# A change to a kernel

A Trainium2 kernel in raw Bass. Each change is traced through the code before it is run; then its result is given, and at the end why.

## The inputs

From the reference program:

~~~python
kernel_name = 'mk_prb_d1_jaxref_r4_5e4d83'
~~~

The reference program's inputs, by name, type and shape:

~~~text
L0_attn_x: float32 [2, 1024, 512]
L0_attn_Wq: float32 [512, 512]
L0_attn_Wk: float32 [512, 512]
L0_attn_Wv: float32 [512, 512]
L0_attn_Wg: float32 [512, 512]
L0_attn_Wo: float32 [512, 512]
L0_attn_gamma: float32 [512]
L0_attn_beta: float32 [512]
L0_ffn_up_kernel: float32 [512, 2048]
L0_ffn_up_bias: float32 [2048]
L0_ffn_down_kernel: float32 [2048, 512]
L0_ffn_down_bias: float32 [512]
~~~

## The kernel

This version passes the check below. Parts that the changes do not touch are left out, as marked.

~~~python
from contextlib import ExitStack
import numpy as np
import concourse.bass as bass
from concourse import mybir
from concourse.alu_op_type import AluOpType as ALU
F32 = mybir.dt.float32
F16 = mybir.dt.float16
BF16 = mybir.dt.bfloat16
I32 = mybir.dt.int32
U16 = mybir.dt.uint16
U8 = mybir.dt.uint8
ACT = mybir.ActivationFunctionType
AX = mybir.AxisListType
P = 128
B, L, D, H = 2, 1024, 512, 16
HD = D // H
F = 4 * D
DT, FT = D // P, F // P
HPT = P // HD
C = 32
TB = 256
TG = B * TB
G = L // TB
NT = TG // P
NCH, CB = TG // C, TB // C
EPS = 1e-5
WS = 1024.0
LEAST = 2.0 ** -28
QB = 32
QW = 1024
EXPONENT = 0x7F800000
LEAST_EXPONENT = float(int(np.float32(1e-30).view(np.int32)) & EXPONENT)
PARTS = {"Ad": 2, "Al": 4, "U": 2, "Y": 4}
LARGE = [("W", j) for j in range(NT)] + [("up", 0)]
# ... lines 35 to 37 left out
AFTER = [("C0", 0, 0)] + [(kind, dt, p) for kind, dts in (
# ... lines 39 to 57 left out
START = 3
OUTPUTS_FROM = START + 22
MAIN = schedule()
OF_FFN = ("W", "up", "dn")
BANK_TURN = [(kind, dt) for kind, dt, part in MAIN if kind in PARTS and part == 0]
QUANTISE_AT = {("C0", 0): 2, ("Ad", 1): 1, ("C1", 0): 1, ("Al", 1): 1, ("Al", 3): 1, ("S", 0): 3}
FIRST = 0
DVE_STEPS = 67
def whole(kind, part):
    return part == PARTS.get(kind, 1) - 1
def first(g):
    return isinstance(g, int) and g == FIRST
class Tally:
    def __init__(self, sem):
        self.sem, self.base, self.n = sem, 0, 0
    def at(self, base):
        self.base, self.n = base, 0
    def mark(self, instruction):
        self.n += 1
        instruction.then_inc(self.sem, 1)
    def now(self):
        return self.base + self.n
class Steps:
    def __init__(self):
        self.next = 0
    def run(self, step, n):
        for _ in range(n):
            step(self.next)
            self.next += 1
def layer_kernel(nc, x, Wq, Wk, Wv, Wg, Wo, gamma, beta, w_up, b_up, w_dn, b_dn, ident, masks, out):
    with ExitStack() as ctx:
        def sb(name, shape, dt):
            return ctx.enter_context(nc.sbuf_tensor(name, shape, dt))
        def sem(name):
            return ctx.enter_context(nc.semaphore(name))
# ... lines 93 to 100 left out
        idf = sb("idf", [P, P], F32)
# ... lines 102 to 112 left out
        xnT = sb("xnT", [P, 2, DT, TG], F16)
        xpT = sb("xpT", [P, 2, DT, TG], F16)
        ynT = sb("ynT", [P, 2, DT, TG], F16)
        q = sb("q", [P, DT, TG], F32)
        k = sb("k", [P, DT, TG], F32)
        pre = sb("pre", [P, DT, TG], F32)
        V = sb("V", [P, DT, TG], F32)
        A = sb("A", [P, DT, NCH, C], F32)
        S = sb("S", [P, DT, B, CB + 1, HD], F32)
        Stmp = sb("Stmp", [P, DT, B, HD], F32)
        suf = sb("suf", [P, 2 * TG], F32)
        Qd = sb("Qd", [P, 2, TG], F32)
        Kd = sb("Kd", [P, 2, TG], F32)
        Q8 = sb("Q8", [P, 2, TG // 2], F32)
        K8 = sb("K8", [P, 2, TG], F32)
        Q16 = sb("Q16", [P, 2, TG // 2], F32)
        K16 = sb("K16", [P, 2, TG], F32)
        KT = sb("KT", [P, 2, TG], F32)
        hid = sb("hid", [P, 2, TG], F32)
        hh = sb("hh", [P, 2, 2, TG], F16)
        qst = ynT[:].rearrange("p h a b -> p h (a b)").bitcast(F32)
        qy = hid[:].rearrange("p a b -> p (a b)")
        qm = hh[:].rearrange("p f h b -> p f (h b)").bitcast(BF16)
        qsign = xr[:].bitcast(BF16)
        qabs = xpT[:, 0, 0:2, :].rearrange("p a b -> p (a b)").bitcast(BF16)
        qsmall = xpT[:, 0, 2:4, :].rearrange("p a b -> p (a b)").bitcast(BF16)
        qblk = sb("qblk", [P, 4, QW // QB], F32)
        idb = sb("idb", [P, P], BF16)
        acc = [ctx.enter_context(nc.psum_tensor(f"acc{j}", [P, D], F32)) for j in range(4)]
        two = [ctx.enter_context(nc.psum_tensor(f"two{j}", [P, D], F32)) for j in range(2)]
        gla = [ctx.enter_context(nc.psum_tensor(f"gla{j}", [P, D], F32)) for j in range(2)]
# ... lines 144 to 162 left out
        q_y = sem("q_y")
# ... lines 164 to 176 left out
        hl_T = sem("hl_T")
        hl_out = sem("hl_out")
        y_T = sem("y_T")
        proj = sem("proj")
        proj_out = sem("proj_out")
        v_out = sem("v_out")
        carry = sem("carry")
# ... lines 184 to 195 left out
        y_out = sem("y_out")
# ... lines 197 to 203 left out
        comb = sem("comb")
# ... lines 205 to 208 left out
        SLICES = [("up", t, s) for t in range(DT) for s in range(F // QW)] + [("dn", 0, s) for s in range(FT * D // QW)]
        def tile_of(dram, g, j):
            return dram[:, j // (NT // B), bass.ds(g, 1), j % (NT // B), :].rearrange("p a d -> p (a d)")
        def ln_index(kind, g):
            if kind == "y":
                return 2 * g + 2
            return 2 * g - 1
        def transposed_index(n):
            return n - 1 if isinstance(n, int) and n == 2 * G else n
        def bank_of(kind, dt):
            return gla[BANK_TURN.index((kind, dt)) % 2]
        def wait_apart(engine, *waits):
            waits = [(s, n if isinstance(n, int) else engine.to_reg(n)) for s, n in waits]
            engine.wait_ge(c_in, 96)
            for s, n in waits:
                engine.wait_ge(s, n)
        block = ctx.enter_context(nc.Block())
        @block.sync
        def _(sp):
            def load_x(g):
                for b in range(B):
                    sp.dma_start(nat[:, b * 2:b * 2 + 2, :],
                                 x_g[:, b, bass.ds(g, 1), :, :].rearrange("p a j d -> p (a j) d")).then_inc(x_in, 16)
            stages = [pre, k, q, V, A]
            load_x(0)
            sp.dma_start(idf[:], ident).then_inc(c_in, 16)
            sp.dma_start(Q8[:, 0, 0:64], masks).then_inc(c_in, 16)
            sp.dma_start(gam[:], gamma.rearrange("(t p) -> p t", p=P), allow_slow_non_contiguous=True).then_inc(c_in, 16)
            sp.dma_start(bet[:], beta.rearrange("(t p) -> p t", p=P), allow_slow_non_contiguous=True).then_inc(c_in, 16)
            sp.dma_start(bup[:], b_up.rearrange("(t p) -> p t", p=P), allow_slow_non_contiguous=True).then_inc(c_in, 16)
            sp.dma_start(row[:], b_dn.rearrange("(a d) -> a d", a=1).to_broadcast([P, D])).then_inc(c_in, 16)
            def load_slice(n):
                kind, t, s = SLICES[n]
                src = up_v[t, s] if kind == "up" else dn_v[s]
                dst = qst[:, n % 2, :] if kind == "up" else qst[:, n % 2, :].rearrange("p (u n) -> p u n", n=D)
                sp.dma_start(dst, src).then_inc(q_in[n % 2], 16)
            for m, w in enumerate((Wg, Wk, Wq, Wv, Wo)):
                dst = stages[m][:] if m < 4 else A[:].rearrange("p a b c -> p a (b c)")
                sp.dma_start(dst, w.rearrange("(t p) n -> p t n", p=P)).then_inc(w_in[m], 16)
                if m in (1, 2):
                    load_slice(m - 1)
            sp.wait_ge(ln_lo, 4)
            load_x(1)
            for n in range(2, len(SLICES)):
                sp.wait_ge(q_T, n - 1)
                load_slice(n)
            sp.wait_ge(hl_out, 4)
            sp.wait_ge(q_ready, len(SLICES))
            sp.dma_start(xpT[:], xnT[:]).then_inc(xp_copied, 16)
            def outputs(g, more):
                for j in range(NT):
                    sp.wait_ge(comb, 4 * (g - 1) + j + 1)
                    sp.dma_start(tile_of(out_g, g - 1, j), xr[:, j % 2, :]).then_inc(out_done[j % 2], 16)
                    if j < 2:
                        sp.wait_ge(out_done[j], 32 * (g - 1) + 16)
                        sp.dma_start(xr[:, j, :], tile_of(x_g, g - 1, j + 2)).then_inc(res_in[j], 16)
                for j in range(2):
                    sp.wait_ge(out_done[j], 32 * g)
                    if more:
                        sp.dma_start(xr[:, j, :], tile_of(x_g, g, j)).then_inc(res_in[j], 16)
            for j in range(2):
                sp.dma_start(xr[:, j, :], tile_of(x_g, 0, j)).then_inc(res_in[j], 16)
            with sp.Fori(1, G) as g:
                sp.wait_ge(ln_lo, 4 * (2 * g + 1))
                load_x((g + 1) % G)
                sp.wait_ge(up_mm, 16 * g)
                sp.dma_start(xpT[:], xnT[:]).then_inc(xp_copied, 16)
                outputs(g, True)
            outputs(G, False)
        @block.gpsimd
        def _(pool):
            nc.gpsimd.memset(eps[:], EPS).then_inc(p_ready, 1)
            nc.gpsimd.memset(half[:], -0.5).then_inc(p_ready, 1)
            def low_halves(n):
                for j in range(NT):
                    pool.wait_ge(ln_hi, 4 * n + j + 1)
                    nc.gpsimd.tensor_tensor(hl[:, j, 1, :], nat[:, j, :], hl[:, j, 0, :], ALU.subtract).then_inc(ln_lo, 1)
            def layer_norm(n, low=True):
                pool.wait_ge(ln_stat, 4 * n + 4)
                nc.gpsimd.tensor_tensor(ve[:], mv[:, :, 1], eps[:], ALU.add).then_inc(ln_ve, 1)
                pool.wait_ge(ln_ve, n + 1)
                nc.gpsimd.tensor_tensor(rstd[:], ve[:], half[:], ALU.pow).then_inc(ln_rstd, 1)
                if low:
                    low_halves(n)
            def residual(g, j):
                pool.wait_ge(res_in[j % 2], 32 * (g - 1) + 16 * (j // 2) + 16)
                nc.gpsimd.tensor_tensor(xr[:, j % 2, :], xr[:, j % 2, :], row[:], ALU.add).then_inc(res_ok, 1)
            def quantise(i):
                if i >= len(SLICES):
                    return
                pool.wait_ge(q_abs, i + 1)
                pool.wait_ge(q_m, i + 1)
                if i:
                    pool.wait_ge(q_code, i)
                nc.gpsimd.tensor_scalar(qsmall, qabs, 0.5, None, ALU.is_ge).then_inc(q_small, 1)
                nc.gpsimd.tensor_scalar(qabs, qabs, 1.5, -2.0, ALU.is_ge, ALU.add).then_inc(q_small, 1)
                pool.wait_ge(q_small, 3 * i + 2)
                nc.gpsimd.tensor_tensor(qsmall, qsmall, qabs, ALU.add).then_inc(q_small, 1)
            def main(g, ffn, rec):
                if ffn:
                    layer_norm(ln_index("y", g - 1))
                    for j in range(2):
                        residual(g, j)
                if first(g):
                    for _ in range(DT):
                        steps.run(quantise, 1)
                for kind, i, part in MAIN:
                    if kind == "up" and ffn:
                        n = FT * (g - 1) + i
                        pool.wait_ge(h_hi, n + 1)
                        if i >= 2:
                            pool.wait_ge(dn_mm, (FT - 1) * (g - 1) + i - 1)
                        nc.gpsimd.tensor_tensor(hh[:, i % 2, 1, :], hid[:, i % 2, :], hh[:, i % 2, 0, :],
                                                ALU.subtract).then_inc(h_lo, 1)
                    if kind == "X0" and rec:
                        layer_norm(ln_index("x", g + 1), low=False)
                    if kind == "X1" and rec:
                        low_halves(ln_index("x", g + 1))
                    if first(g) and whole(kind, part):
                        steps.run(quantise, QUANTISE_AT.get((kind, i), 0))
                if ffn:
                    for j in range(2, NT):
                        residual(g, j)
            steps = Steps()
            pool.wait_ge(p_ready, 2)
            layer_norm(0)
            for m in range(5):
                steps.run(quantise, 1)
            pool.wait_ge(row_ok, 1)
            main(FIRST, False, True)
            with pool.Fori(1, G) as g:
                main(g, True, True)
            main(G, True, False)
        @block.scalar
        def _(act):
            def transposed(n, dst, j):
                act.wait_ge(hl_T, 4 * transposed_index(n) + j + 1)
                src = two[j % 2][:].bitcast(F16).rearrange("p (h t c) -> p h t c", h=2, t=DT)
                nc.scalar.activation(dst[:, :, :, j * P:(j + 1) * P], src, ACT.Copy).then_inc(hl_out, 1)
            def quantise(i):
                if i < len(SLICES):
                    cut = qy.bitcast(BF16).rearrange("p (n two) -> p n two", two=2)[:, :, 1]
                    act.wait_ge(q_y, i + 1)
                    if i:
                        act.wait_ge(q_small, 3 * i)
                    nc.scalar.activation(qabs, cut, ACT.Abs).then_inc(q_abs, 1)
                    if i >= 2:
                        act.wait_ge(q_code, i - 1)
                    nc.scalar.activation(qsign[:, i % 2, :], cut, ACT.Sign).then_inc(q_sign, 1)
                if i >= 2:
                    kind, t, s = SLICES[i - 2]
                    dst = (wup[:, t, s * QW:(s + 1) * QW] if kind == "up" else
                           wdn[:, s * (QW // D):(s + 1) * (QW // D), :].rearrange("p a b -> p (a b)"))
                    act.wait_ge(q_TT, i - 1)
                    nc.scalar.activation(dst, back, ACT.Copy).then_inc(q_ready, 1)
            def main(g, ffn, rec):
                if rec:
                    if not first(g):
                        act.wait_ge(xp_copied, 16 * g)
                    for j in range(NT):
                        transposed(0 if first(g) else ln_index("x", g), xnT, j)
                    if ffn:
                        act.wait_ge(y_T, 4 * g)
                    for dt in range(DT):
                        n = 16 * g + 4 * dt
                        act.wait_ge(proj, n + 1)
                        nc.scalar.activation(pre[:, dt, :], proj_bank[0][:], ACT.Sigmoid, scale=1.0 / WS).then_inc(proj_out, 1)
                        act.wait_ge(proj, n + 2)
                        nc.scalar.activation(k[:, dt, :], proj_bank[1][:], ACT.Copy, scale=1.0 / WS).then_inc(proj_out, 1)
                        act.wait_ge(proj, n + 3)
                        nc.scalar.activation(q[:, dt, :], proj_bank[2][:], ACT.Copy,
                                             scale=HD ** -0.5 / WS / WS).then_inc(proj_out, 1)
                        if first(g):
                            steps.run(quantise, 1)
                if ffn:
                    for j in range(NT):
                        transposed(ln_index("y", g - 1), ynT, j)
                for kind, i, part in MAIN:
                    if kind == "up" and ffn:
                        n = FT * (g - 1) + i
                        act.wait_ge(up_mm, n + 1)
                        if i >= 2:
                            act.wait_ge(h_lo, n - 1)
                        nc.scalar.activation(hid[:, i % 2, :], two[i % 2][:], ACT.Gelu_apprx_tanh,
                                             bias=bup[:, i:i + 1]).then_inc(h_f, 1)
                        act.wait_ge(h_f, n + 1)
                        if i >= 2:
                            act.wait_ge(dn_mm, (FT - 1) * (g - 1) + i - 1)
                        nc.scalar.activation(hh[:, i % 2, 0, :], hid[:, i % 2, :], ACT.Copy).then_inc(h_hi, 1)
                    if kind == "U" and whole(kind, part) and rec:
                        act.wait_ge(u_mm, 4 * g + i + 1)
                        if ffn and i == 0:
                            act.wait_ge(carry, g)
                        nc.scalar.activation(S[:, i, :, 1:, :],
                                             bank_of("U", i)[:].rearrange("p (b c v) -> p b c v", b=B, c=CB),
                                             ACT.Copy).then_inc(u_out, 1)
                    if kind == "Y" and whole(kind, part) and rec:
                        act.wait_ge(y_mm, 4 * g + i + 1)
                        nc.scalar.activation(pre[:, i, :], bank_of("Y", i)[:], ACT.Copy).then_inc(y_out, 1)
                    if first(g) and whole(kind, part):
                        steps.run(quantise, QUANTISE_AT.get((kind, i), 0))
            steps = Steps()
            act.wait_ge(c_ready, 1)
            for m in range(5):
                for t in range(DT):
                    n = DT * m + t
                    act.wait_ge(w_T, n + 1)
                    bank = proj_bank[n % 4]
                    if m == 4:
                        if t >= 2:
                            act.wait_ge(row_mm, t - 1)
                        nc.scalar.activation(Kd[:, :, :].rearrange("p a b -> p (a b)")[:, (t % 2) * D:(t % 2 + 1) * D],
                                             bank[:], ACT.Copy).then_inc(wo_copy, 1)
                        nc.scalar.activation(woT[:, 0, t, :], bank[:], ACT.Identity,
                                             scale=gam[:, t:t + 1]).then_inc(w_hi, 1)
                    else:
                        nc.scalar.activation(wT[:, m, 0, t, :], bank[:], ACT.Copy, scale=WS).then_inc(w_hi, 1)
                steps.run(quantise, 1)
            main(FIRST, False, True)
# ... lines 428 to 431 left out
        def _(dve):
            chain = Tally(dve_step)
            def link(instruction):
                chain.mark(instruction)
                dve.wait_ge(dve_step, chain.now())
            def statistics(n, src, ready, count):
                for j in range(NT):
                    dve.wait_ge(ready, count(j))
                    chain.mark(nc.vector.bn_stats(st[:, j, :], src(j)))
                    wait_apart(dve, (dve_step, chain.now()))
                    nc.vector.bn_aggr(mv[:, j, :], st[:, j, :]).then_inc(ln_stat, 1)
            def normalise(n, src):
                dve.wait_ge(ln_rstd, n + 1)
                for j in range(NT):
                    nc.vector.tensor_scalar(nat[:, j, :], src(j), mv[:, j, 0:1], rstd[:, j:j + 1],
                                            ALU.subtract, ALU.mult).then_inc(ln_norm, 1)
                for j in range(NT):
                    dve.wait_ge(ln_norm, 4 * n + j + 1)
                    nc.vector.tensor_copy(hl[:, j, 0, :], nat[:, j, :]).then_inc(ln_hi, 1)
            def v_transposed(g, dt):
                dve.wait_ge(proj, 16 * g + 4 * dt + 4)
                nc.vector.transpose(V[:, dt, :], proj_bank[3][:]).then_inc(v_out, 1)
            def of(t, hf):
                return t[:, 2 * hf:2 * hf + 2, :].rearrange("p a b -> p (a b)")
            def blocks(ap, c):
                return ap.rearrange("p (n c) -> p n c", c=c)
            def double(hf, c):
                p, s = blocks(of(pre, hf), 2 * c), blocks(suf[:], 2 * c)
                n = 2 * TG // (2 * c)
                link(nc.vector.tensor_tensor(s[:, :, 0:c], s[:, :, 0:c],
                                             p[:, :, 2 * c - 1:2 * c].to_broadcast([P, n, c]), ALU.mult))
                link(nc.vector.tensor_tensor(p[:, :, c:2 * c], p[:, :, c:2 * c],
                                             p[:, :, c - 1:c].to_broadcast([P, n, c]), ALU.mult))
            def decays(g, hf):
                dve.wait_ge(proj_out, 12 * g + 6 * hf + 6)
                a = of(pre, hf)
                link(nc.vector.tensor_scalar(a, a, LEAST, None, ALU.max))
                pairs, s2 = blocks(a, 2), blocks(suf[:], 2)
                chain.mark(nc.vector.memset(s2[:, :, 1:2], 1.0))
                link(nc.vector.tensor_copy(s2[:, :, 0:1], pairs[:, :, 1:2]))
                link(nc.vector.tensor_tensor(pairs[:, :, 1:2], pairs[:, :, 1:2], pairs[:, :, 0:1], ALU.mult))
                double(hf, 2)
            def in_block(g, hf):
                if hf:
                    dve.wait_ge(a_d, 4 * g + 2)
                p, s = blocks(of(pre, hf), 8), blocks(suf[:], 8)
                qv, kv = blocks(of(q, hf), 8), blocks(of(k, hf), 8)
                qd, kd = (blocks(t[:].rearrange("p a b -> p (a b)"), 8) for t in (Qd, Kd))
                chain.mark(nc.vector.reciprocal(qd[:, :, 0:4], s[:, :, 0:4]))
                chain.mark(nc.vector.reciprocal(kd[:, :, 4:8], p[:, :, 4:8]))
                chain.mark(nc.vector.tensor_tensor(qd[:, :, 4:8], qv[:, :, 4:8], p[:, :, 4:8], ALU.mult))
                link(nc.vector.tensor_tensor(kd[:, :, 0:4], kv[:, :, 0:4], s[:, :, 0:4], ALU.mult))
                chain.mark(nc.vector.tensor_tensor(qd[:, :, 0:4], qd[:, :, 0:4], qv[:, :, 0:4], ALU.mult))
                nc.vector.tensor_tensor(kd[:, :, 4:8], kd[:, :, 4:8], kv[:, :, 4:8], ALU.mult).then_inc(qk_d, 1)
            def level(g, hf, c, Ql, Kl):
                if hf and c == 8:
                    dve.wait_ge(a_l, 4 * g + 2)
                n = 2 * TG // (2 * c)
                p, s = blocks(of(pre, hf), 2 * c), blocks(suf[:], 2 * c)
                qv, kv = blocks(of(q, hf), 2 * c), blocks(of(k, hf), 2 * c)
                ql = Ql[:].rearrange("p a (n c) -> p (a n) c", c=c)
                kl = blocks(Kl[:].rearrange("p a b -> p (a b)"), 2 * c)
                chain.mark(nc.vector.tensor_tensor(ql, qv[:, :, c:2 * c], p[:, :, c:2 * c], ALU.mult))
                nc.vector.tensor_tensor(kl[:, :, 0:c], kv[:, :, 0:c], s[:, :, 0:c], ALU.mult).then_inc(qk_l, 1)
            def whole_chunk(g, hf):
                chain.mark(nc.vector.tensor_tensor(of(q, hf), of(q, hf), of(pre, hf), ALU.mult))
                nc.vector.tensor_tensor(of(k, hf), of(k, hf), suf[:], ALU.mult).then_inc(qk_c, 1)
                dve.wait_ge(qk_c, 2 * g + hf + 1)
                if hf:
                    dve.wait_ge(u_mm, 4 * g + 2)
                nc.vector.transpose(KT[:].rearrange("p a b -> p (a b)"), of(k, hf)).then_inc(k_T, 1)
            def rest_of_chain(g, hf):
                double(hf, 4)
                level(g, hf, 8, Q8, K8)
                double(hf, 8)
                level(g, hf, 16, Q16, K16)
                double(hf, 16)
                whole_chunk(g, hf)
            def spread(m, lo, dims):
                return m[:, None, lo:lo + dims]
            def weights_out_in_block(g, dt):
                wait_apart(dve, (a_d, 4 * g + dt + 1))
                nc.vector.copy_predicated(A[:, dt, :, :], msk[:, 0:32].unsqueeze(1).to_broadcast([P, NCH, C]),
                                          bank_of("Ad", dt)[:].rearrange("p (c t) -> p c t", t=C)).then_inc(a_d_out, 1)
            def weights_out_levels(g, dt):
                wait_apart(dve, (a_l, 4 * g + dt + 1), (a_d_out, 4 * g + dt + 1))
                src = bank_of("Al", dt)
                to = A[:, dt, :, :].rearrange("p c (h u e) -> p c h u e", h=2, u=2)[:, :, :, 1, :]
                chain.mark(nc.vector.copy_predicated(
                    to, msk[:, 32:48].rearrange("p (h e) -> p h e", h=2).unsqueeze(1).to_broadcast([P, NCH, 2, 8]),
                    src[:, 0:TG // 2].rearrange("p (c h e) -> p c h e", h=2, e=8)))
                wait_apart(dve, (dve_step, chain.now()))
                nc.vector.copy_predicated(A[:, dt, :, 16:32], msk[:, 48:64].unsqueeze(1).to_broadcast([P, NCH, 16]),
                                          src[:, TG // 2:TG].rearrange("p (c t) -> p c t", t=16)).then_inc(a_l_out, 1)
            def states(g):
                dve.wait_ge(u_out, 4 * g + 4)
                dec = pre[:].rearrange("p a (b c t) -> p a b c t", b=B, c=CB)
                for c in range(CB):
                    d = dec[:, :, :, c, C - 1:C].to_broadcast([P, DT, B, HD])
                    link(nc.vector.tensor_tensor(Stmp[:], S[:, :, :, c, :], d, ALU.mult))
                    add = nc.vector.tensor_tensor(S[:, :, :, c + 1, :], S[:, :, :, c + 1, :], Stmp[:], ALU.add)
                    if c < CB - 1:
                        link(add)
                    else:
                        add.then_inc(s_ok, 1)
            def combine(g, j):
                dve.wait_ge(acc_ok, 4 * (g - 1) + j + 1)
                dve.wait_ge(res_ok, 4 * (g - 1) + j + 1)
                nc.vector.scalar_tensor_tensor(xr[:, j % 2, :], acc[j][:], 1.0 / WS, xr[:, j % 2, :],
                                               ALU.mult, ALU.add).then_inc(comb, 1)
            def quantise(i):
                nb = QW // QB
                def blk(ap):
                    return ap.rearrange("p (n b) -> p n b", b=QB)
                if i < len(SLICES):
                    kind, t, s = SLICES[i]
                    amax, inv, scl = qblk[:, 0, :], qblk[:, 1, :], qblk[:, 2 + i % 2, :]
                    dve.wait_ge(q_T, i + 1)
                    up = 0 if kind == "up" else 10
                    for h in range(2):
                        r = slice(h * nb // 2, (h + 1) * nb // 2)
                        chain.mark(nc.vector.tensor_reduce(amax[:, r], blk(acc[h][:]), AX.X, ALU.max,
                                                           apply_absolute_value=True))
                    dve.wait_ge(dve_step, chain.now())
                    e = amax.bitcast(I32)
                    link(nc.vector.tensor_scalar(e, e, EXPONENT, None, ALU.bitwise_and))
                    link(nc.vector.tensor_scalar(scl.bitcast(I32), e, LEAST_EXPONENT, float((up - 3) << 23), ALU.max, ALU.add))
                    link(nc.vector.tensor_scalar(inv.bitcast(I32), scl.bitcast(I32), -1.0, float((254 + up) << 23), ALU.mult, ALU.add))
                    if i:
                        dve.wait_ge(q_sign, i)
                    for h in range(2):
                        r = slice(h * nb // 2, (h + 1) * nb // 2)
                        y = nc.vector.tensor_tensor(blk(qy[:, h * D:(h + 1) * D]), blk(acc[h][:]),
                                                    inv[:, r].unsqueeze(2).to_broadcast([P, nb // 2, QB]), ALU.mult)
                        if h:
                            y.then_inc(q_y, 1)
                if 1 <= i <= len(SLICES):
                    n = i - 1
                    m = qm[:, n % 2, :]
                    scl = qblk[:, 2 + n % 2, :].bitcast(BF16).rearrange("p (n two) -> p n two", two=2)[:, :, 1:2]
                    dve.wait_ge(q_small, 3 * n + 3)
                    link(nc.vector.tensor_tensor(m, m, qsmall, ALU.add))
                    link(nc.vector.tensor_tensor(blk(m), blk(m), scl.to_broadcast([P, nb, QB]), ALU.mult))
                    dve.wait_ge(q_sign, n + 1)
                    nc.vector.tensor_tensor(m, m, qsign[:, n % 2, :], ALU.mult).then_inc(q_code, 1)
                if i < len(SLICES):
                    m = qm[:, i % 2, :]
                    dve.wait_ge(q_abs, i + 1)
                    if i >= 2:
                        dve.wait_ge(q_TT, i - 1)
                    link(nc.vector.tensor_scalar(m, qabs, 2.0, 12.0, ALU.max, ALU.min))
                    bits = m.bitcast(U16)
                    link(nc.vector.tensor_scalar(bits, bits, 32.0, None, ALU.add))
                    nc.vector.tensor_scalar(bits, bits, 0xFFC0, None, ALU.bitwise_and).then_inc(q_m, 1)
                    dve.wait_ge(q_m, i + 1)
            def main(g, ffn, rec):
                y_src = lambda j: acc[j][:]
                if ffn:
                    n = ln_index("y", g - 1)
                    statistics(n, y_src, y_T, lambda j: 4 * (g - 1) + j + 1)
                    dve.wait_ge(hl_T, 4 * transposed_index(n))
                    normalise(n, y_src)
                if rec:
                    if ffn:
                        nc.vector.tensor_copy(S[:, :, :, 0, :], S[:, :, :, CB, :]).then_inc(carry, 1)
                    more = 1 if first(g) else 0
                    v_transposed(g, 0)
                    steps.run(quantise, more)
                    v_transposed(g, 1)
                    steps.run(quantise, more)
                    decays(g, 0)
                    v_transposed(g, 2)
                    steps.run(quantise, more)
                    in_block(g, 0)
                    v_transposed(g, 3)
                    steps.run(quantise, more)
                    rest_of_chain(g, 0)
                for kind, i, part in MAIN:
                    if rec and whole(kind, part):
                        if kind == "C0":
                            decays(g, 1)
                        if kind == "C1":
                            in_block(g, 1)
                        if kind == "C2":
                            rest_of_chain(g, 1)
                        if kind == "Ad":
                            weights_out_in_block(g, i)
                        if kind == "Al":
                            weights_out_levels(g, i)
                        if kind == "X0":
                            n = ln_index("x", g + 1)
                            statistics(n, lambda j: nat[:, j, :], x_in, lambda j: 32 * (g + 2))
                            dve.wait_ge(hl_T, 4 * transposed_index(n))
                            normalise(n, lambda j: nat[:, j, :])
                        if kind == "S":
                            states(g)
                    if (kind, i) == ("dn", FT - 1) and ffn:
                        for j in range(NT):
                            combine(g, j)
                    if first(g) and whole(kind, part):
                        steps.run(quantise, QUANTISE_AT.get((kind, i), 0))
            steps = Steps()
            dve.wait_ge(c_in, 96)
            chain.mark(nc.vector.tensor_copy(idb[:], idf[:]))
            chain.mark(nc.vector.tensor_copy(idh[:], idf[:]))
            chain.mark(nc.vector.tensor_copy(msk[:], Q8[:, 0, 0:64]))
            chain.mark(nc.vector.memset(K8[:], 0.0))
            chain.mark(nc.vector.memset(K16[:], 0.0))
            chain.mark(nc.vector.memset(S[:, :, :, 0, :], 0.0))
            link(nc.vector.tensor_copy(Qd[:].rearrange("p a b -> p (a b)")[:, 0:DT * P].rearrange("p (t c) -> p t c", c=P),
                                       bet[:].unsqueeze(2).to_broadcast([P, DT, P])))
            nc.vector.tensor_scalar(gam[:], gam[:], WS, None, ALU.mult).then_inc(c_ready, 1)
            statistics(0, lambda j: nat[:, j, :], x_in, lambda j: 32)
            normalise(0, lambda j: nat[:, j, :])
            dve.wait_ge(c_ready, 1)
            for m in range(5):
                for t in range(DT):
                    dve.wait_ge(w_hi, DT * m + t + 1)
                    bank = proj_bank[(DT * m + t) % 4]
                    dst, hi, s = ((woT[:, 1, t, :], woT[:, 0, t, :], gam[:, t:t + 1]) if m == 4 else
                                  (wT[:, m, 1, t, :], wT[:, m, 0, t, :], WS))
                    nc.vector.scalar_tensor_tensor(dst, bank[:], s, hi, ALU.mult, ALU.subtract).then_inc(w_lo, 1)
                steps.run(quantise, 1)
            dve.wait_ge(row_mm, DT)
            nc.vector.tensor_tensor(row[:], row[:], acc[2][:], ALU.add).then_inc(row_ok, 1)
            dve.wait_ge(w_T, 5 * DT)
            link(nc.vector.memset(A[:], 0.0))
            main(FIRST, False, True)
            before = chain.now()
            with dve.Fori(1, G) as g:
                chain.at(before + (g - 1) * DVE_STEPS)
                main(g, True, True)
                assert chain.n == DVE_STEPS, chain.n
            chain.at(before + (G - 1) * DVE_STEPS)
            main(G, True, False)
        @block.tensor
        def _(pe):
            def halves_T(n, j):
                pe.wait_ge(ln_lo, 4 * n + j + 1)
                if j >= 2:
                    pe.wait_ge(hl_out, 4 * transposed_index(n) + j - 1)
                bank = two[j % 2][:].bitcast(F16).rearrange("p (h t c) -> p h t c", h=2, t=DT)
                for h in range(2):
                    for t in range(DT):
                        last = nc.tensor.transpose(bank[:, h, t, :], hl[:, j, h, t * P:(t + 1) * P], idh[:])
                last.then_inc(hl_T, 1)
            def project(g, dt):
                for m in range(4):
                    if dt and m < 3:
                        pe.wait_ge(proj_out, 12 * g + 3 * (dt - 1) + m + 1)
                    if dt and m == 3:
                        pe.wait_ge(v_out, 4 * g + dt)
                    for t in range(DT):
                        w = wT[:, m, :, t, dt * P:(dt + 1) * P]
                        for a, b in ((0, 0), (0, 1), (1, 0)):
                            last = nc.tensor.matmul(proj_bank[m][:], w[:, a, :], xnT[:, b, t, :],
                                                    start=(t == 0 and (a, b) == (0, 0)), stop=(t == DT - 1 and a == 1))
                    last.then_inc(proj, 1)
            def up(g, f):
                n = FT * (g - 1) + f
                if f >= 2:
                    pe.wait_ge(h_f, n - 1)
                for t in range(DT):
                    for b in range(2):
                        last = nc.tensor.matmul(two[f % 2][:], wup[:, t, f * P:(f + 1) * P], xpT[:, b, t, :],
                                                start=(t == 0 and b == 0), stop=(t == DT - 1 and b == 1))
                last.then_inc(up_mm, 1)
            def down(g, f):
                pe.wait_ge(h_lo, FT * (g - 1) + f + 1)
                for j in range(NT):
                    for b in range(2):
                        last = nc.tensor.matmul(acc[j][:], hh[:, f % 2, b, j * P:(j + 1) * P], wdn[:, f, :],
                                                start=False, stop=(f == FT - 1 and b == 1))
                    if f == FT - 1:
                        last.then_inc(acc_ok, 1)
                if f < FT - 1:
                    last.then_inc(dn_mm, 1)
            def output_projection(g, j):
                for t in range(DT):
                    for a, b in ((0, 0), (0, 1), (1, 0)):
                        nc.tensor.matmul(acc[j][:], ynT[:, a, t, j * P:(j + 1) * P], woT[:, b, t, :],
                                         start=(t == 0 and (a, b) == (0, 0)), stop=False)
            def turn(g, kind, dt):
                n = BANK_TURN.index((kind, dt))
                if n < 2:
                    return []
                k2, d2 = BANK_TURN[n - 2]
                return [({"Ad": a_d_out, "Al": a_l_out, "U": u_out, "Y": y_out}[k2], 4 * g + d2 + 1)]
            def tiles(dst, lhsT, rhs, start=True, stop=True):
                for i in range(HPT):
                    r = slice(HD * i, HD * (i + 1))
                    last = nc.tensor.matmul(dst[r], lhsT[r], rhs[r], start=start, stop=stop)
                return last
            def chunks_of(kind, part):
                n = NCH // PARTS[kind]
                return range(n * part, n * (part + 1))
            def weights_in_block(g, dt, part):
                if part == 0:
                    wait_apart(pe, *turn(g, "Ad", dt), (qk_d, 2 * g + dt // 2 + 1))
                for c in chunks_of("Ad", part):
                    r = slice(C * c, C * (c + 1))
                    last = tiles(bank_of("Ad", dt)[:, r], Kd[:, dt % 2, r], Qd[:, dt % 2, r])
                if whole("Ad", part):
                    last.then_inc(a_d, 1)
            def weights_levels(g, dt, part):
                l, bank = dt % 2, bank_of("Al", dt)
                if part == 0:
                    wait_apart(pe, *turn(g, "Al", dt), (qk_l, 4 * g + 2 * (dt // 2) + 2))
                for c in chunks_of("Al", part):
                    r, h = slice(C * c, C * (c + 1)), slice(16 * c, 16 * (c + 1))
                    tiles(bank[:, h], K8[:, l, r], Q8[:, l, h])
                    last = tiles(bank[:, TG // 2 + 16 * c:TG // 2 + 16 * (c + 1)], K16[:, l, r], Q16[:, l, h])
                if whole("Al", part):
                    last.then_inc(a_l, 1)
            def chunk_states(g, dt, part):
                if part == 0:
                    wait_apart(pe, *turn(g, "U", dt), (k_T, 2 * g + dt // 2 + 1), (v_out, 4 * g + dt + 1))
                for c in chunks_of("U", part):
                    r = slice(C * c, C * (c + 1))
                    last = tiles(bank_of("U", dt)[:, r], KT[:, dt % 2, r], V[:, dt, r])
                if whole("U", part):
                    last.then_inc(u_mm, 1)
            def outputs(g, dt, part):
                if part == 0:
                    wait_apart(pe, *turn(g, "Y", dt), (a_l_out, 4 * g + dt + 1), (s_ok, g + 1))
                for c in chunks_of("Y", part):
                    r = slice(C * c, C * (c + 1))
                    tiles(bank_of("Y", dt)[:, r], V[:, dt, r], A[:, dt, c, :], True, False)
                    last = tiles(bank_of("Y", dt)[:, r], S[:, dt, c // CB, c % CB, :], q[:, dt, r], False, True)
                if whole("Y", part):
                    last.then_inc(y_mm, 1)
            def quantise(i):
                if i < len(SLICES):
                    pe.wait_ge(q_in[i % 2], 16 * (i // 2 + 1))
                    if i:
                        pe.wait_ge(q_y, i)
                    for b in range(QW // P):
                        last = nc.tensor.transpose(acc[b // 4][:, (b % 4) * P:(b % 4 + 1) * P],
                                                   qst[:, i % 2, b * P:(b + 1) * P], idf[:])
                    last.then_inc(q_T, 1)
                if i >= 2:
                    pe.wait_ge(q_code, i - 1)
                    if i >= 3:
                        pe.wait_ge(q_ready, i - 2)
                    for b in range(QW // P):
                        last = nc.tensor.transpose(back[:, b * P:(b + 1) * P], qm[:, i % 2, b * P:(b + 1) * P], idb[:])
                    last.then_inc(q_TT, 1)
            def main(g, ffn, rec):
                if rec:
                    for j in range(NT):
                        halves_T(0 if first(g) else ln_index("x", g), j)
                if ffn:
                    for j in range(NT):
                        pe.wait_ge(y_out, 4 * g)
                        for t in range(DT):
                            last = nc.tensor.transpose(acc[j][:, t * P:(t + 1) * P], pre[:, t, j * P:(j + 1) * P], idf[:])
                        last.then_inc(y_T, 1)
                if rec:
                    pe.wait_ge(hl_out, (4 if first(g) else 4 * ln_index("x", g) + 4))
                    for dt in range(DT):
                        project(g, dt)
                        if first(g):
                            steps.run(quantise, 1)
                    pe.wait_ge(proj_out, 12 * g + 12)
                    pe.wait_ge(v_out, 4 * g + 4)
                if ffn:
                    n = ln_index("y", g - 1)
                    for j in range(NT):
                        halves_T(n, j)
                if ffn:
                    pe.wait_ge(hl_out, 4 * transposed_index(ln_index("y", g - 1)) + 4)
                    pe.wait_ge(xp_copied, 16 * g)
                    pe.wait_ge(q_ready, len(SLICES))
                for kind, i, part in MAIN:
                    if ffn and kind == "W":
                        output_projection(g, i)
                    if ffn and kind == "up":
                        up(g, i)
                    if ffn and kind == "dn":
                        down(g, i)
                    if rec and kind == "Ad":
                        weights_in_block(g, i, part)
                    if rec and kind == "Al":
                        weights_levels(g, i, part)
                    if rec and kind == "U":
                        chunk_states(g, i, part)
                    if rec and kind == "Y":
                        outputs(g, i, part)
                    if first(g) and whole(kind, part):
                        steps.run(quantise, QUANTISE_AT.get((kind, i), 0))
                if ffn and rec:
                    pe.wait_ge(comb, 4 * g)
            steps = Steps()
            pe.wait_ge(c_in, 96)
            for m in range(5):
                pe.wait_ge(w_in[m], 16)
                stage = (pre, k, q, V, A)[m]
                for t in range(DT):
                    n = DT * m + t
                    if n >= 4:
                        pe.wait_ge(w_lo, n - 3)
                    bank = proj_bank[n % 4]
                    for o in range(DT):
                        src = stage[:, o, t * P:(t + 1) * P] if m < 4 else stage[:, o, :, :].rearrange("p a b -> p (a b)")[:, t * P:(t + 1) * P]
                        last = nc.tensor.transpose(bank[:, o * P:(o + 1) * P], src, idf[:])
                    last.then_inc(w_T, 1)
                    if m == 4:
                        pe.wait_ge(wo_copy, t + 1)
                        mm = nc.tensor.matmul(acc[2][:], Qd[:].rearrange("p a b -> p (a b)")[:, t * P:(t + 1) * P],
                                              Kd[:].rearrange("p a b -> p (a b)")[:, (t % 2) * D:(t % 2 + 1) * D],
                                              start=(t == 0), stop=(t == DT - 1))
                        mm.then_inc(row_mm, 1)
                steps.run(quantise, 1)
            pe.wait_ge(w_lo, 5 * DT)
            main(FIRST, False, True)
            with pe.Fori(1, G) as g:
                main(g, True, True)
            main(G, True, False)
_INS = ["L0_attn_x", "L0_attn_Wq", "L0_attn_Wk", "L0_attn_Wv", "L0_attn_Wg", "L0_attn_Wo", "L0_attn_gamma",
        "L0_attn_beta", "L0_ffn_up_kernel", "L0_ffn_up_bias", "L0_ffn_down_kernel", "L0_ffn_down_bias"]
def constants():
    s = np.arange(P)[:, None] % C
    t, u = np.arange(C)[None, :], np.arange(16)[None, :]
    in_block = (s // 8 == t // 8) & (s <= t)
    t8 = 16 * (u // 8) + 8 + u % 8
    level8 = (s // 16 == t8 // 16) & (s % 16 < 8)
    level16 = (s < 16) & (u >= 0)
    return np.eye(P, dtype=np.float32), np.concatenate([in_block, level8, level16], axis=1).astype(np.float32)
def kernel(**inputs):
# ... lines 861 to 868 left out
    for name, a in named:
        arrays[f"in_{name}_dram"] = a
        args.append(nc.dram_tensor(f"in_{name}_dram", a.shape, _mybir.dt.from_np(a.dtype), kind="ExternalInput").ap())
    out = nc.dram_tensor("out_0_dram", (B, L, D), _mybir.dt.float32, kind="ExternalOutput").ap()
# ... lines 873 to 876 left out
~~~

## The check

Each version is built for the chip and then run in the instruction-level simulator with its race detector on. The run must end, and the outputs must be finite and agree with the reference within bounds. A version can fail by a data race, a semaphore race, a deadlock, NaN or inf, wrong values, a read of memory that it has not written, or a refusal by the build. The simulator fills memory that was never written with NaN and refuses most reads of bytes that still belong to an earlier tile. The race detector takes semaphore waits and drains, with what follows from them, as order. Queue order serves between TensorE's matmuls and transposes, except in the row-tile case below; on another engine it does not order a compute instruction's write after an earlier compute instruction's read, whatever the distance. It also counts as data races, when nothing orders them, two engines on one PSUM bank and 32-partition quadrant, reads included; two matmuls from different row tiles of one tiling mode into one bank and quadrant; and two Pool instructions in which different Q7 cores both read or both write the same 16 partitions, the cores being counted from each operand's start partition. A wait on an engine's compute instruction covers its earlier compute instructions. Most reads of SBUF or PSUM bytes last written under another tensor's name are refused, padding included.

## Change 1, to the kernel above

~~~diff
--- before.py
+++ after.py
@@ -124,9 +124,9 @@
         Qd = sb("Qd", [P, 2, TG], F32)
         Kd = sb("Kd", [P, 2, TG], F32)
         Q8 = sb("Q8", [P, 2, TG // 2], F32)
-        K8 = sb("K8", [P, 2, TG], F32)
         Q16 = sb("Q16", [P, 2, TG // 2], F32)
-        K16 = sb("K16", [P, 2, TG], F32)
+        K8_16 = sb("K8_16", [P, DT, TG], F32)
+        K8, K16, y = K8_16[:, 0:2, :], K8_16[:, 2:4, :], K8_16
         KT = sb("KT", [P, 2, TG], F32)
         hid = sb("hid", [P, 2, TG], F32)
         hh = sb("hh", [P, 2, 2, TG], F16)
@@ -341,9 +341,9 @@
             main(G, True, False)
         @block.scalar
         def _(act):
-            def transposed(n, dst, j):
+            def transposed(n, dst, j, bank):
                 act.wait_ge(hl_T, 4 * transposed_index(n) + j + 1)
-                src = two[j % 2][:].bitcast(F16).rearrange("p (h t c) -> p h t c", h=2, t=DT)
+                src = bank[:].bitcast(F16).rearrange("p (h t c) -> p h t c", h=2, t=DT)
                 nc.scalar.activation(dst[:, :, :, j * P:(j + 1) * P], src, ACT.Copy).then_inc(hl_out, 1)
             def quantise(i):
                 if i < len(SLICES):
@@ -366,10 +366,11 @@
                     if not first(g):
                         act.wait_ge(xp_copied, 16 * g)
                     for j in range(NT):
-                        transposed(0 if first(g) else ln_index("x", g), xnT, j)
-                    if ffn:
-                        act.wait_ge(y_T, 4 * g)
+                        transposed(0 if first(g) else ln_index("x", g), xnT, j, two[j % 2])
                     for dt in range(DT):
+                        if dt == DT - 1 and ffn:
+                            for j in range(NT):
+                                transposed(ln_index("y", g - 1), ynT, j, acc[j])
                         n = 16 * g + 4 * dt
                         act.wait_ge(proj, n + 1)
                         nc.scalar.activation(pre[:, dt, :], proj_bank[0][:], ACT.Sigmoid, scale=1.0 / WS).then_inc(proj_out, 1)
@@ -380,9 +381,9 @@
                                              scale=HD ** -0.5 / WS / WS).then_inc(proj_out, 1)
                         if first(g):
                             steps.run(quantise, 1)
-                if ffn:
+                if not rec:
                     for j in range(NT):
-                        transposed(ln_index("y", g - 1), ynT, j)
+                        transposed(ln_index("y", g - 1), ynT, j, acc[j])
                 for kind, i, part in MAIN:
                     if kind == "up" and ffn:
                         n = FT * (g - 1) + i
@@ -404,7 +405,7 @@
                                              ACT.Copy).then_inc(u_out, 1)
                     if kind == "Y" and whole(kind, part) and rec:
                         act.wait_ge(y_mm, 4 * g + i + 1)
-                        nc.scalar.activation(pre[:, i, :], bank_of("Y", i)[:], ACT.Copy).then_inc(y_out, 1)
+                        nc.scalar.activation(y[:, i, :], bank_of("Y", i)[:], ACT.Copy).then_inc(y_out, 1)
                     if first(g) and whole(kind, part):
                         steps.run(quantise, QUANTISE_AT.get((kind, i), 0))
             steps = Steps()
@@ -490,7 +491,7 @@
                 p, s = blocks(of(pre, hf), 2 * c), blocks(suf[:], 2 * c)
                 qv, kv = blocks(of(q, hf), 2 * c), blocks(of(k, hf), 2 * c)
                 ql = Ql[:].rearrange("p a (n c) -> p (a n) c", c=c)
-                kl = blocks(Kl[:].rearrange("p a b -> p (a b)"), 2 * c)
+                kl = blocks(Kl.rearrange("p a b -> p (a b)"), 2 * c)
                 chain.mark(nc.vector.tensor_tensor(ql, qv[:, :, c:2 * c], p[:, :, c:2 * c], ALU.mult))
                 nc.vector.tensor_tensor(kl[:, :, 0:c], kv[:, :, 0:c], s[:, :, 0:c], ALU.mult).then_inc(qk_l, 1)
             def whole_chunk(g, hf):
@@ -561,10 +562,10 @@
                         dve.wait_ge(q_sign, i)
                     for h in range(2):
                         r = slice(h * nb // 2, (h + 1) * nb // 2)
-                        y = nc.vector.tensor_tensor(blk(qy[:, h * D:(h + 1) * D]), blk(acc[h][:]),
+                        scaled = nc.vector.tensor_tensor(blk(qy[:, h * D:(h + 1) * D]), blk(acc[h][:]),
                                                     inv[:, r].unsqueeze(2).to_broadcast([P, nb // 2, QB]), ALU.mult)
                         if h:
-                            y.then_inc(q_y, 1)
+                            scaled.then_inc(q_y, 1)
                 if 1 <= i <= len(SLICES):
                     n = i - 1
                     m = qm[:, n % 2, :]
@@ -585,17 +586,17 @@
                     nc.vector.tensor_scalar(bits, bits, 0xFFC0, None, ALU.bitwise_and).then_inc(q_m, 1)
                     dve.wait_ge(q_m, i + 1)
             def main(g, ffn, rec):
-                y_src = lambda j: acc[j][:]
+                if rec:
+                    v_transposed(g, 0)
+                    if ffn:
+                        nc.vector.tensor_copy(S[:, :, :, 0, :], S[:, :, :, CB, :]).then_inc(carry, 1)
                 if ffn:
                     n = ln_index("y", g - 1)
-                    statistics(n, y_src, y_T, lambda j: 4 * (g - 1) + j + 1)
+                    statistics(n, lambda j: acc[j][:], y_T, lambda j: 4 * (g - 1) + j + 1)
                     dve.wait_ge(hl_T, 4 * transposed_index(n))
-                    normalise(n, y_src)
+                    normalise(n, lambda j: acc[j][:])
                 if rec:
-                    if ffn:
-                        nc.vector.tensor_copy(S[:, :, :, 0, :], S[:, :, :, CB, :]).then_inc(carry, 1)
                     more = 1 if first(g) else 0
-                    v_transposed(g, 0)
                     steps.run(quantise, more)
                     v_transposed(g, 1)
                     steps.run(quantise, more)
@@ -635,8 +636,8 @@
             chain.mark(nc.vector.tensor_copy(idb[:], idf[:]))
             chain.mark(nc.vector.tensor_copy(idh[:], idf[:]))
             chain.mark(nc.vector.tensor_copy(msk[:], Q8[:, 0, 0:64]))
-            chain.mark(nc.vector.memset(K8[:], 0.0))
-            chain.mark(nc.vector.memset(K16[:], 0.0))
+            chain.mark(nc.vector.memset(K8, 0.0))
+            chain.mark(nc.vector.memset(K16, 0.0))
             chain.mark(nc.vector.memset(S[:, :, :, 0, :], 0.0))
             link(nc.vector.tensor_copy(Qd[:].rearrange("p a b -> p (a b)")[:, 0:DT * P].rearrange("p (t c) -> p t c", c=P),
                                        bet[:].unsqueeze(2).to_broadcast([P, DT, P])))
@@ -666,11 +667,9 @@
             main(G, True, False)
         @block.tensor
         def _(pe):
-            def halves_T(n, j):
+            def halves_T(n, j, bank):
                 pe.wait_ge(ln_lo, 4 * n + j + 1)
-                if j >= 2:
-                    pe.wait_ge(hl_out, 4 * transposed_index(n) + j - 1)
-                bank = two[j % 2][:].bitcast(F16).rearrange("p (h t c) -> p h t c", h=2, t=DT)
+                bank = bank[:].bitcast(F16).rearrange("p (h t c) -> p h t c", h=2, t=DT)
                 for h in range(2):
                     for t in range(DT):
                         last = nc.tensor.transpose(bank[:, h, t, :], hl[:, j, h, t * P:(t + 1) * P], idh[:])
@@ -776,28 +775,42 @@
                     for b in range(QW // P):
                         last = nc.tensor.transpose(back[:, b * P:(b + 1) * P], qm[:, i % 2, b * P:(b + 1) * P], idb[:])
                     last.then_inc(q_TT, 1)
+            def y_transposed(g):
+                pe.wait_ge(y_out, 4 * g)
+                for j in range(NT):
+                    for t in range(DT):
+                        last = nc.tensor.transpose(acc[j][:, t * P:(t + 1) * P], y[:, t, j * P:(j + 1) * P], idf[:])
+                    last.then_inc(y_T, 1)
             def main(g, ffn, rec):
                 if rec:
+                    n = 0 if first(g) else ln_index("x", g)
                     for j in range(NT):
-                        halves_T(0 if first(g) else ln_index("x", g), j)
+                        if j >= 2:
+                            pe.wait_ge(hl_out, 4 * n + j - 1)
+                        halves_T(n, j, two[j % 2])
+                    pe.wait_ge(hl_out, 4 * n + 4)
+                    project(g, 0)
+                    if first(g):
+                        steps.run(quantise, 1)
                 if ffn:
-                    for j in range(NT):
-                        pe.wait_ge(y_out, 4 * g)
-                        for t in range(DT):
-                            last = nc.tensor.transpose(acc[j][:, t * P:(t + 1) * P], pre[:, t, j * P:(j + 1) * P], idf[:])
-                        last.then_inc(y_T, 1)
+                    if rec:
+                        pe.wait_ge(v_out, 4 * g + 1)
+                    else:
+                        pe.wait_ge(comb, 4 * (g - 1))
+                    y_transposed(g)
                 if rec:
-                    pe.wait_ge(hl_out, (4 if first(g) else 4 * ln_index("x", g) + 4))
-                    for dt in range(DT):
+                    for dt in range(1, DT):
+                        if dt == DT - 1 and ffn:
+                            for j in range(NT):
+                                halves_T(ln_index("y", g - 1), j, acc[j])
                         project(g, dt)
                         if first(g):
                             steps.run(quantise, 1)
                     pe.wait_ge(proj_out, 12 * g + 12)
                     pe.wait_ge(v_out, 4 * g + 4)
-                if ffn:
-                    n = ln_index("y", g - 1)
+                else:
                     for j in range(NT):
-                        halves_T(n, j)
+                        halves_T(ln_index("y", g - 1), j, acc[j])
                 if ffn:
                     pe.wait_ge(hl_out, 4 * transposed_index(ln_index("y", g - 1)) + 4)
                     pe.wait_ge(xp_copied, 16 * g)
@@ -819,8 +832,6 @@
                         outputs(g, i, part)
                     if first(g) and whole(kind, part):
                         steps.run(quantise, QUANTISE_AT.get((kind, i), 0))
-                if ffn and rec:
-                    pe.wait_ge(comb, 4 * g)
             steps = Steps()
             pe.wait_ge(c_in, 96)
             for m in range(5):
~~~

### Trace

**Step 1. Hunks in order.**
- SBUF: `K8`, `K16` become slices of `K8_16` [P, 4, TG] F32, and `y` names the whole of it. The byte total is unchanged.
- ACT `transposed` takes its PSUM bank as an argument.
- ACT `main`: the `y_T` wait is gone. The y transposes are drained from `acc[j]` before dt 3, or alone when `not rec`.
- ACT "Y" copies go to `y` instead of `pre`.
- DVE `level`: `Kl.rearrange` without `[:]`. In `quantise` a local is renamed `scaled`.
- DVE `main`: `v_transposed(g, 0)` comes first, then the carry copy, then the y statistics.
- Memsets take `K8`, `K16` as access patterns.
- PE: `halves_T` loses its `hl_out` wait, and the caller now waits. `y_transposed` runs after `project(g, 0)`; the y halves go to `acc[j]` before `project(g, 3)`. The final `comb` wait is removed; `v_out` or `comb` is waited before `y_transposed`.

**Step 2. Names and shapes.** A slice of a tensor is an access pattern, so `K8[:, l, r]`, `memset(K8, 0.0)` and `Kl.rearrange("p a b -> p (a b)")` are formed normally. Lanes 0:2 and 2:4 are each contiguous, 1024 elements. `acc[j]` is [128, 512] F32, bitcast to 1024 F16 = 2·4·128, the same view that `two` had. Every writer and reader of the merged bytes uses the name `K8_16`.

**Step 3. Do K8 and K16 still need their zeros?** `level` writes only `kl[:, :, 0:c]`. The other columns were zero from the memset; after trip 0 they hold y values. In `weights_levels`, K8 is lhsT, so its columns become output rows s. For K8, c = 8, columns with s%16 ≥ 8 are stale. The mask `level8` demands `s % 16 < 8`. For K16, c = 16, columns s ≥ 16 are stale, and `level16` demands `s < 16`. `copy_predicated` leaves the stale rows out of A, and each output row depends on its own lhsT column only. At g = 0 the stale columns are memset zeros; at g = 1 and g = 3 they are finite y. Neither wrong values nor NaN comes from here.

**Step 4. y against the DVE writes of K8 and K16.** ACT writes `y[:, i, :]` after `y_mm`. PE `outputs` had waited `(s_ok, g + 1)`; `states` needs `u_out` 4g+4, and U for dt 2 and 3 needs `k_T` 2g+2, incremented after both `level` calls of hf 1. The writes are ordered. In the other direction, `level(g, 0, ...)` overwrites y of g−1. DVE has first waited `y_T` up to 4(g−1)+4 = 4g in `statistics`, after all the PE reads of y. For g = 1 that is y_T 4.

**Step 5. y against PE reads of K8 and K16 in one trip.** Y(0) overwrites lane 0, which Al(2) reads; Y(1) overwrites lane 1, which Al(3) reads. `outputs` waits only `a_l_out` of its own dt. If Al(3) preceded Y(0) on PE, `y_mm` would cover its reads. The body of `schedule` is left out, so this place is not settled by a printed line. Nothing printed shows Y ahead of Al(3).

**Step 6. Is pre free at the next trip without the removed `y_T` wait?** That wait protected PE's reads of y in `pre`; PE now reads `y`. The remaining readers of `pre` are DVE, the last being `states`. ACT has waited `y_mm` 4g in trip g−1, PE had waited `s_ok` g before it, and that increment sits on the last DVE add. Sigmoid into `pre` is ordered. `q` has its PE readers covered by the same `y_mm`.

**Step 7. project(g, 0) now precedes the y_out wait.** The definition of `proj_bank` is left out. The old code issued `project(g, 0)` straight after the transposes into `acc` while DVE read `acc`, with no wait on DVE, so a passing version cannot have `acc` in it; `two` and `gla` remain. Could ACT still be reading a `gla` bank for Y(3) of g−1? PE waits `hl_out, 4 * n + 4` first, n = 2g−1: 8 at g = 1, 16 at g = 2. Those increments are on ACT copies issued after the Y copies, so they cover them. The `two` halves are drained by the same wait. It also separates the row-tiled Y matmuls from the full-array ones, because ACT had waited `y_mm`.

**Step 8. Halves into two[0] and two[1], without the comb wait.** Previous readers are the Gelu activations. The last `down` of trip g−1 waits `h_lo` 16(g−2)+16, which follows `h_hi`, which follows the Gelu. At g = 1 the previous users were projections, covered by `proj_out` 12 and `v_out` 4. For j = 2, 3 the caller waits 4n+1 and 4n+2, as before.

**Step 9. acc without the comb wait.** DVE `combine` of trip g−1 comes before `v_transposed(g, 0)` in the DVE stream, and `y_transposed` waits `v_out, 4 * g + 1`. A wait covers the earlier DVE instructions. For g = G = 4 the wait is `comb` 12, the total after trip 3. At g = 1 the earlier readers of `acc` on DVE are the quantise steps and the addition of `acc[2]` to `row`, covered by `v_out` 5. ACT reads `back`, whose bank is not printed; ACT's Y copies come later if the schedule keeps S before Y, and `y_out` 4 then covers them. The steps number 5+4+9 = 18, as needed for 16 slices plus two.

**Step 10. y halves into acc[j].** DVE `normalise` reads `acc[j]` with `ln_norm`, waits 4n+j+1 for it, then increments `ln_hi`; Pool then increments `ln_lo`; PE waits `ln_lo` 4n+j+1. The bank is free. ACT drains it after `hl_T`, and `output_projection` waits `hl_out` 4·index+4, with start=True. Four different banks make the dropped j ≥ 2 wait unneeded.

**Step 11. Carry and V moved.** The carry copy writes S slot 0, read by the Y matmuls of g−1. DVE has just waited `proj` 16g+4, a PE increment issued after those matmuls and after PE's `s_ok` wait. This covers slot 0 and the read of slot CB. V[:, 0] has the same cover. ACT's U copy still waits `carry` g. mv, st and hl are reached only after `y_T` and `hl_T`, which follow PE's `ln_lo` waits for x(g). The DVE chain marks are unchanged, so 67 holds.

**Step 12. Deadlock.** At g = 1: PE project 0 → DVE V0 (v_out 5) → PE y_transposed → DVE statistics → Pool rstd → DVE normalise, needing `hl_T` 8, already given by groups 0 and 1. PE project 1 gives `proj` 24 for V1; project 2 waits `v_out` 6, then V2 follows `decays` (`proj_out` 18, ACT dt 0 and 1). PE y halves need `ln_lo` 9 to 12 from Pool. ACT stops before dt 3 on `hl_T` 9; PE issues those transposes before project 3, whose waits are for ACT dt 2 and V2. No cycle. At G, group 2G transposes at index 2G−1 on both sides: `hl_T` 28+j+1 after 28 given, with `ln_lo` 32+j+1.

**Step 13. Weighing.** The riskiest new access is y over K8 and K16. The masks close its values, and `y_T` and `s_ok` close its DVE order. The PE order of Al(3) before Y(0) rests on unprinted lines, with no sign against it. The early `project(g, 0)` is closed by `hl_out, 4 * n + 4`, and the removed `comb` wait by `v_out, 4 * g + 1`. The forecast is that the version passes; a data race on K8_16 is the likeliest failure otherwise.

Verdict before the run: it passes the check (chance of passing: 84 in 100).

### Result

The version passed the check.

## Why change 1 passed

A near version failed with a data race:

~~~text
RaceCondition: Single-core race (core 0)
READ(S) without proper synchronization with prior op WRITE(S) which is DVE instruction #353, but this READ is only synchronized with DVE instructions through #352.
Prior Instruction I-1932 : DVE TensorCopy out=[dt.float32@S_set:[[2304, 128], [288, 8], [1, 32]]] in=[dt.float32@S_set+256:[[2304, 128], [288, 8], [1, 32]]]  update:S[carry]++1
Current Instruction I-4152 :  PE Matmult out=[dt.float32@gla0_set:[[512, 32], [1, 32]]] in=[dt.float32@q_set:[[2048, 32], [1, 32]], dt.float32@S_set:[[2304, 32], [1, 32]]] start_tensor_calc=False stop_tensor_calc=True tile_size=(32, 32) tile_position=(0, 0) 
~~~

From that version to this one:

~~~diff
--- before.py
+++ after.py
@@ -588,7 +588,7 @@
             def main(g, ffn, rec):
                 if rec:
+                    v_transposed(g, 0)
                     if ffn:
                         nc.vector.tensor_copy(S[:, :, :, 0, :], S[:, :, :, CB, :]).then_inc(carry, 1)
-                    v_transposed(g, 0)
                 if ffn:
                     n = ln_index("y", g - 1)
~~~

The easiest place to break is the carry copy, `nc.vector.tensor_copy(S[:, :, :, 0, :], S[:, :, :, CB, :])`. It overwrites slot 0 of `S`, which the previous trip's Y matmuls read where `c % CB` is 0. The old order put `statistics` first, and its `y_T` waits covered those matmuls. This version moves the copy ahead of `statistics`, so another wait must do that work.

That line is `v_transposed(g, 0)`, whose first act is `dve.wait_ge(proj, 16 * g + 4 * dt + 4)`. PE issues `project(g, 0)` after all matmuls of trip g-1, and by the check's stated rule a wait on an engine's compute instruction covers its earlier compute instructions. The copy therefore follows every old read of slot 0.

The near version had the two statements the other way round. The message pairs the carry copy, I-1932, DVE #353, with I-4152, a Y matmul that reads `S` from its start, and says PE was synchronised only through #352. A Y matmul of the same trip is ordered after the carry by `(s_ok, g + 1)`. The same wait orders the Y matmuls of later trips, so the unordered reader is the preceding trip's, probably trip 0 against the copy at g = 1. It could read the new state in place of its own.

On a chip. No chip run of this version is shown, and a pass in the simulator leaves that open.

The trace in hindsight. The forecast was right. Step 11 decided it: it found the `proj` 16g+4 wait in front of the carry copy. Step 13 nevertheless named `K8_16` as the riskiest access, while the near version broke at the carry. Recounted: 5+4+9 = 18 quantise steps for 16 slices plus two, `comb` 12 at G = 4, `hl_out` 8 at g = 1 and 16 at g = 2, `proj` 24 and `v_out` 6. Steps 5, 7 and 9 rested on the unprinted `schedule`, `proj_bank` and `back`. The pass settles for the simulator that no unordered access arose there, Al(2) against Y(0) and Al(3) against Y(1) included; it does not print the order.

To carry over. When a state copy is moved ahead of a block, list the waits that block gave it, and check that a wait issued before the copy still covers the previous iteration's readers on the other engine.
